# Operands of the tensor-engine warm-up matmuls in the gated cross-attention and FFN block

A Trainium2 kernel in raw Bass, reviewed for correctness before it was run.

## The reference

~~~python
import numpy as np
import jax
import jax.numpy as jnp
def _softmax(x, axis=-1):
    return jax.nn.softmax(x, axis=axis)
def _gelu(x):
    return jax.nn.gelu(x, approximate=True)
def _silu(x):
    return jax.nn.silu(x)
def _sigmoid(x):
    return jax.nn.sigmoid(x)
def _layernorm(x, axis=-1, eps=1e-05):
    m = jnp.mean(x, axis=axis, keepdims=True)
    v = jnp.var(x, axis=axis, keepdims=True)
    return (x - m) / jnp.sqrt(v + eps)
def _scatter_add(tgt, idx, src, axis=0):
    return tgt.at[idx].add(src)
def _segment_sum(src, seg, n):
    return jax.ops.segment_sum(src, seg, n)
kernel_name = 'mk_flamingo_gated_d1_seqx_r8_08dbc1'
def setup_inputs(seed: int=0):
    np.random.seed(seed)
    _w = jnp.asarray
    def _rec_inputs():
        import jax
        import jax.numpy as jnp
        _rk = jax.random.key(seed)
        x = 0.0001212 + 1 * jax.random.normal(jax.random.fold_in(_rk, 1), (8, 128, 512), jnp.float32)
        _lenS = 128 - jax.random.randint(jax.random.fold_in(_rk, 7), (8,), 0, max(1, 128 // 4) + 1, jnp.int32)
        _lenS2 = 128 - jax.random.randint(jax.random.fold_in(_rk, 8), (8,), 0, max(1, 128 // 4) + 1, jnp.int32)
        _ctx_4096P = jax.random.normal(jax.random.fold_in(_rk, 11), (8, 16, 512), jnp.float32)
        _ctx_4096c = jax.random.dirichlet(jax.random.fold_in(_rk, 511), 0.3 * jnp.ones((16,), jnp.float32), (8, 128))
        _ctx_4096t = jnp.einsum('bsk,bkd->bsd', _ctx_4096c, _ctx_4096P)
        _ctx_4096t = _ctx_4096t * jax.lax.rsqrt(jnp.mean(jnp.square(_ctx_4096t)) + 1e-12) * 0.953939
        ctx_4096 = -0.000125008 + 0.999885 * (_ctx_4096t + 0.3 * jax.random.normal(jax.random.fold_in(_rk, 611), (8, 128, 512), jnp.float32))
        _g = jax.random.normal(jax.random.fold_in(_rk, 9001), (2, 1), jnp.float32)
        _g = jnp.sign(_g) * jnp.maximum(jnp.abs(_g), 1.0) + (_g == 0) * 1.0
        g_xattn = _g[0]
        g_ffn = _g[1]
        return (x, ctx_4096, g_xattn, g_ffn)
    x, ctx_4096, g_xattn, g_ffn = _rec_inputs()
    def _L0_xattn_setup():
        import jax, jax.numpy as jnp
        import numpy as np
        N, C, S = (16, 64, 512)
        rng = jax.random.key(seed)
        k1, k2, k3 = jax.random.split(rng, 3)
        return {'key': jax.random.normal(k1, (N, C, S), dtype=jnp.float32), 'value': jax.random.normal(k2, (N, C, S), dtype=jnp.float32), 'query': jax.random.normal(k3, (N, C, S), dtype=jnp.float32)}
    _L0_xattn_all = _L0_xattn_setup()
    _L0_xattn_in = {k: v for k, v in _L0_xattn_all.items() if k in ()}
    del _L0_xattn_all
    def _L0_ffn_setup():
        import jax, jax.numpy as jnp
        import numpy as np
        HID, INT, LAT, NE, K = (512, 1024, 256, 8, 2)
        LN_EPS = 1e-05
        def _layernorm(x, gamma, beta):
            mu = jnp.mean(x, axis=-1, keepdims=True)
            var = jnp.var(x, axis=-1, keepdims=True)
            return (x - mu) * jax.lax.rsqrt(var + LN_EPS) * gamma + beta
        key = jax.random.key(seed)
        ks = jax.random.split(key, 8)
        s = lambda d: 1.0 / np.sqrt(d)
        return {'hidden_states': jax.random.normal(ks[0], (4, 256, HID), jnp.float32), 'gate_w': jax.random.normal(ks[1], (HID, NE), jnp.float32) * s(HID), 'up_w': jax.random.normal(ks[2], (HID, INT), jnp.float32) * s(HID), 'down_w': jax.random.normal(ks[3], (INT, HID), jnp.float32) * s(INT), 'fc1_w': jax.random.normal(ks[4], (HID, LAT), jnp.float32) * s(HID), 'fc2_w': jax.random.normal(ks[5], (LAT, HID), jnp.float32) * s(LAT), 'expert_w': jax.random.normal(ks[6], (LAT, LAT), jnp.float32), 'ln_gamma': jnp.ones((HID,), jnp.float32), 'ln_beta': jnp.zeros((HID,), jnp.float32)}
    _L0_ffn_all = _L0_ffn_setup()
    _L0_ffn_in = {k: v for k, v in _L0_ffn_all.items() if k in ('gate_w', 'up_w', 'down_w', 'fc1_w', 'fc2_w', 'expert_w', 'ln_gamma', 'ln_beta')}
    del _L0_ffn_all
    return {'x': x, 'ctx_4096': ctx_4096, 'g_xattn': g_xattn, 'g_ffn': g_ffn, 'L0_ffn_gate_w': _L0_ffn_in['gate_w'], 'L0_ffn_up_w': _L0_ffn_in['up_w'], 'L0_ffn_down_w': _L0_ffn_in['down_w'], 'L0_ffn_fc1_w': _L0_ffn_in['fc1_w'], 'L0_ffn_fc2_w': _L0_ffn_in['fc2_w'], 'L0_ffn_expert_w': _L0_ffn_in['expert_w'], 'L0_ffn_ln_gamma': _L0_ffn_in['ln_gamma'], 'L0_ffn_ln_beta': _L0_ffn_in['ln_beta']}
def reference(x, ctx_4096, g_xattn, g_ffn, L0_ffn_gate_w, L0_ffn_up_w, L0_ffn_down_w, L0_ffn_fc1_w, L0_ffn_fc2_w, L0_ffn_expert_w, L0_ffn_ln_gamma, L0_ffn_ln_beta):
    import jax
    import jax.numpy as jnp
    def _L0_xattn_ref(key, value, query):
        import jax, jax.numpy as jnp
        import numpy as np
        N, C, S = (16, 64, 512)
        KC = key.shape[1]
        sim = jnp.einsum('ncs,nds->ncd', key, query) * KC ** (-0.5)
        sim = jax.nn.softmax(sim, axis=1)
        context = jnp.einsum('ncd,nds->ncs', sim, value)
        return context
    def _L0_ffn_ref(hidden_states, gate_w, up_w, down_w, fc1_w, fc2_w, expert_w, ln_gamma, ln_beta):
        import jax, jax.numpy as jnp
        import numpy as np
        HID, INT, LAT, NE, K = (512, 1024, 256, 8, 2)
        LN_EPS = 1e-05
        def _layernorm(x, gamma, beta):
            mu = jnp.mean(x, axis=-1, keepdims=True)
            var = jnp.var(x, axis=-1, keepdims=True)
            return (x - mu) * jax.lax.rsqrt(var + LN_EPS) * gamma + beta
        logits = jnp.einsum('bsh,he->bse', hidden_states, gate_w)
        routing_weights, selected_experts = jax.lax.top_k(logits, K)
        h = jax.nn.relu(jnp.einsum('bsh,hi->bsi', hidden_states, up_w)) ** 2
        shared_out = jnp.einsum('bsi,ih->bsh', h, down_w)
        x_latent = jnp.einsum('bsh,hl->bsl', hidden_states, fc1_w)
        expert_out = jnp.einsum('bsl,lm->bsm', x_latent, expert_w)
        moe_out = expert_out * jnp.sum(routing_weights, axis=-1, keepdims=True)
        routed_out = jnp.einsum('bsl,lh->bsh', moe_out, fc2_w)
        return _layernorm(shared_out + routed_out, ln_gamma, ln_beta)
    x = x + jnp.tanh(g_xattn[0]) * _L0_xattn_ref(ctx_4096, ctx_4096, _layernorm(x, axis=-1))
    x = x + jnp.tanh(g_ffn[0]) * _L0_ffn_ref(_layernorm(x, axis=-1), L0_ffn_gate_w, L0_ffn_up_w, L0_ffn_down_w, L0_ffn_fc1_w, L0_ffn_fc2_w, L0_ffn_expert_w, L0_ffn_ln_gamma, L0_ffn_ln_beta)
    return x
_drawn_inputs = setup_inputs
def setup_inputs(seed=0):
    import zlib
    import numpy as np
    out = dict(_drawn_inputs(seed))
    spreads = {'L0_ffn_ln_gamma': (1.0, 0.2), 'L0_ffn_ln_beta': (0.0, 0.1)}
    factors = {}
    for name, (base, spread) in spreads.items():
        noise = np.random.default_rng([zlib.crc32(name.encode()), seed]).standard_normal(out[name].shape)
        drawn = base * np.exp(spread * noise) if base else spread * noise
        out[name] = jnp.asarray(drawn.astype(out[name].dtype))
    for name, factor in factors.items():
        out[name] = (out[name] * factor).astype(out[name].dtype)
    return out
~~~

## The kernel before

This version failed with a data race:

~~~text
RaceCondition: Single-core race (core 0)
WRITE(normed) without proper synchronization with prior op READ(normed) which is PE instruction #8, but this WRITE is only synchronized with PE instructions through #0.
Prior Instruction I-201 :  PE Matmult out=[dt.float32@up_bank0_set:[[512, 128], [1, 128]]] in=[dt.float32@normed_set:[[1024, 128], [1, 128]], dt.float32@normed_set:[[1024, 128], [1, 128]]] start_tensor_calc=True stop_tensor_calc=True tile_size=(128, 128) tile_position=(0, 0) 
Current Instruction I-1537 : DVE TensorScalarPtr wait:S[rstd_x_ready]>=1 out=[dt.float32@normed_set:[[1024, 128], [1, 512]]] in=[dt.float32@xs_set:[[4096, 128], [1, 512]], dt.float32@moments_x_set:[[4, 128], [1, 1]], dt.float32@rstd_x_set:[[2, 128], [1, 1]]] op0=AluOpType.subtract reverse0=False op1=AluOpType.mult reverse1=False apply_transpose=False is_tensor_scalar_addr=False is_scalar_tensor_tensor=False is_tensor_tensor_scan=False negate_second_output=False  update:S[q_ready]++1
~~~

~~~python
from contextlib import ExitStack
import concourse.bass as bass
from concourse import mybir
F32 = mybir.dt.float32
F32R = mybir.dt.float32r
ALU = mybir.AluOpType
ACT = mybir.ActivationFunctionType
AX = mybir.AxisListType
P = 128
PAIR = 2
EPS = 1e-5
RING = 6
WARM_UP = 8
def flamingo_block(nc, x, ctx_in, g_xattn, g_ffn, gate_w, up_w, down_w, fc1_w, fc2_w, expert_w,
                   ln_gamma, ln_beta, out):
    BATCH, TOK, HID = x.shape
    INNER = up_w.shape[1]
    LAT = fc1_w.shape[1]
    NE = gate_w.shape[1]
    KH = HID // P
    KI = INNER // P
    KL = LAT // P
    GROUPS = BATCH // PAIR
    GT = PAIR * TOK
    UPS = KI // PAIR
    HALF = HID // 2
    SCALE = float(TOK) ** -0.5
    assert TOK == P and HID == 512 and GT * PAIR == 512 and NE == 8
    assert KL * HID == KI // 2 * GT
    def nth(n, b):
        return PAIR * n + b + 1
    def is_first(g):
        return isinstance(g, int) and g == 0
    def is_second(g):
        return isinstance(g, int) and g == 1
    stack = ExitStack()
    with stack:
        def sb(name, shape, dt=F32):
            return stack.enter_context(nc.sbuf_tensor(name, shape, dt))
        def bank(name):
            return stack.enter_context(nc.psum_tensor(name, [P, 512], F32))
        def sem(name):
            return stack.enter_context(nc.semaphore(name))
        up_bank = [bank("up_bank0"), bank("up_bank1")]
        down_bank = [bank("down_bank0"), bank("down_bank1")]
        routed_banks = stack.enter_context(nc.psum_tensor("routed_banks", [P, 2, 512], F32))
        ctx_bank = bank("ctx_bank")
        tok_bank = bank("tok_bank")
        xs = sb("xs", [P, BATCH, HID])
        ctx = sb("ctx", [P, PAIR, HID])
        v_hi = sb("v_hi", [P, PAIR, HID], F32R)
        v_lo = sb("v_lo", [P, PAIR, HID], F32R)
        ctxT_hi = sb("ctxT_hi", [P, PAIR, KH, TOK], F32R)
        ctxT_lo = sb("ctxT_lo", [P, PAIR, KH, TOK], F32R)
        qT_hi = sb("qT_hi", [P, PAIR, KH, TOK], F32R)
        qT_lo = sb("qT_lo", [P, PAIR, KH, TOK], F32R)
        normed = sb("normed", [P, PAIR, HID])
        hT_hi = sb("hT_hi", [P, KH, GT], F32R)
        hT_lo = sb("hT_lo", [P, KH, GT], F32R)
        act2 = sb("act2", [P, 2, PAIR, GT])
        act2_hi = sb("act2_hi", [P, KI, GT], F32R)
        act2_lo = sb("act2_lo", [P, KI, GT], F32R)
        fc1T_hi, latW_hi = (act2_hi[:, at * KI // 2:(at + 1) * KI // 2, :].rearrange("p (l a) t -> p l (a t)", l=KL)
                            for at in range(2))
        fc1T_lo, latW_lo = (act2_lo[:, at * KI // 2:(at + 1) * KI // 2, :].rearrange("p (l a) t -> p l (a t)", l=KL)
                            for at in range(2))
        y = sb("y", [P, PAIR, HID])
        probs = sb("probs", [P, PAIR, TOK])
        probs_hi = sb("probs_hi", [P, PAIR, TOK], F32R)
        probs_lo = sb("probs_lo", [P, PAIR, TOK], F32R)
        raw = sb("raw", [P, RING, 1024])
        raw_expert = sb("raw_expert", [P, KL * LAT])
        up_hi = sb("up_hi", [P, UPS, KH, PAIR * P], F32R)
        up_lo = sb("up_lo", [P, UPS, KH, PAIR * P], F32R)
        down_hi = sb("down_hi", [P, KI, HID], F32R)
        down_lo = sb("down_lo", [P, KI, HID], F32R)
        W_hi = sb("W_hi", [P, KH, 2, HALF + NE], F32R)
        W_lo = sb("W_lo", [P, KH, 2, HALF + NE], F32R)
        expert_hi = sb("expert_hi", [P, KL, LAT], F32R)
        expert_lo = sb("expert_lo", [P, KL, LAT], F32R)
        fc2_hi = sb("fc2_hi", [P, KL, HID], F32R)
        fc2_lo = sb("fc2_lo", [P, KL, HID], F32R)
        gate = sb("gate", [P, KH, NE])
        gamma = sb("gamma", [P, HID])
        beta = sb("beta", [P, HID])
        gates = sb("gates", [P, 2])
        ident = sb("ident", [P, P])
        neg_half = sb("neg_half", [P, 1])
        LNS = ("x", "x1", "y")
        stats = {k: sb(f"stats_{k}", [P, PAIR, 6]) for k in LNS}
        moments = {k: sb(f"moments_{k}", [P, PAIR, 2]) for k in LNS}
        rstd = {k: sb(f"rstd_{k}", [P, PAIR, 1]) for k in LNS}
        neg_max = sb("neg_max", [P, PAIR, 1])
        exp_sum = sb("exp_sum", [P, PAIR, 1])
        exp_inv = sb("exp_inv", [P, PAIR, 1])
        row_max = sb("row_max", [P, PAIR, 1])
        top8 = sb("top8", [P, PAIR, 8])
        route = sb("route", [P, PAIR])
        x_loaded = [sem(f"x_loaded{b}") for b in range(PAIR)]
        ctx_loaded = [sem(f"ctx_loaded{b}") for b in range(PAIR)]
        gates_loaded = sem("gates_loaded")
        gate_loaded = sem("gate_loaded")
        affine_loaded = sem("affine_loaded")
        PIECES = ["fc1", "fc2", "up0", "up1", "up2", "up3"] + [f"down{j}" for j in range(UPS)]
        raw_loaded = {k: sem(f"{k}_loaded") for k in PIECES + ["expert"]}
        out_stored = sem("out_stored")
        waits_passed = sem("waits_passed")
        ident_zeroed = sem("ident_zeroed")
        ident_ready = sem("ident_ready")
        half_ready = sem("half_ready")
        warm_ready = sem("warm_ready")
        tanh_ready = sem("tanh_ready")
        affine_ready = sem("affine_ready")
        hi_ready = {k: sem(f"{k}_hi_ready") for k in PIECES[1:] + ["expert"]}
        lo_ready = {k: sem(f"{k}_lo_ready") for k in PIECES[1:] + ["expert"]}
        gate_hi_ready = sem("gate_hi_ready")
        gate_lo_ready = sem("gate_lo_ready")
        fc1T_made = sem("fc1T_made")
        fc1T_hi_ready = sem("fc1T_hi_ready")
        fc1T_lo_ready = sem("fc1T_lo_ready")
        latW_made = sem("latW_made")
        latW_hi_ready = sem("latW_hi_ready")
        latW_lo_ready = sem("latW_lo_ready")
        W_made = sem("W_made")
        W_hi_ready = sem("W_hi_ready")
        W_lo_ready = sem("W_lo_ready")
        stats_ready = {k: sem(f"stats_{k}_ready") for k in LNS}
        moments_ready = {k: sem(f"moments_{k}_ready") for k in LNS}
        var_ready = {k: sem(f"var_{k}_ready") for k in LNS}
        rstd_ready = {k: sem(f"rstd_{k}_ready") for k in LNS}
        q_ready = sem("q_ready")
        v_hi_ready = sem("v_hi_ready")
        v_lo_ready = sem("v_lo_ready")
        ctxT_made = sem("ctxT_made")
        ctxT_hi_ready = sem("ctxT_hi_ready")
        ctxT_lo_ready = sem("ctxT_lo_ready")
        qT_made = sem("qT_made")
        qT_hi_ready = sem("qT_hi_ready")
        qT_lo_ready = sem("qT_lo_ready")
        scores_made = sem("scores_made")
        row_max_ready = sem("row_max_ready")
        neg_max_ready = sem("neg_max_ready")
        exp_ready = sem("exp_ready")
        exp_inv_ready = sem("exp_inv_ready")
        probs_ready = sem("probs_ready")
        probs_hi_ready = sem("probs_hi_ready")
        probs_lo_ready = sem("probs_lo_ready")
        attended = sem("attended")
        x1_ready = sem("x1_ready")
        h_ready = sem("h_ready")
        hT_made = sem("hT_made")
        hT_hi_ready = sem("hT_hi_ready")
        hT_lo_ready = sem("hT_lo_ready")
        up_made = sem("up_made")
        relu_ready = sem("relu_ready")
        square_ready = sem("square_ready")
        act2_hi_ready = sem("act2_hi_ready")
        act2_lo_ready = sem("act2_lo_ready")
        top_ready = sem("top_ready")
        route_ready = sem("route_ready")
        routed_made = sem("routed_made")
        scaled_ready = sem("scaled_ready")
        down_made = sem("down_made")
        y_ready = sem("y_ready")
        x1_beta_ready = sem("x1_beta_ready")
        y_gamma_ready = sem("y_gamma_ready")
        out_ready = sem("out_ready")
        def flat(t, *at):
            v = t[(slice(None),) + at]
            return v.rearrange("p a b -> p (a b)") if len(v.shape) == 3 else v
        def slot(k, size):
            return raw[:, PIECES.index(k) % RING, 0:size]
        piece = {
            "fc1": (fc1_w.rearrange("(k p) l -> p k l", p=P), slot("fc1", KH * LAT), None, None),
            "expert": (expert_w.rearrange("(k p) l -> p k l", p=P), raw_expert[:],
                       flat(expert_hi), flat(expert_lo)),
            "fc2": (fc2_w.rearrange("(k p) n -> p k n", p=P), slot("fc2", KL * HID), flat(fc2_hi), flat(fc2_lo)),
        }
        for j in range(UPS):
            piece[f"up{j}"] = (up_w.rearrange("(k p) i -> p k i", p=P)[:, :, j * PAIR * P:(j + 1) * PAIR * P],
                               slot(f"up{j}", KH * PAIR * P), flat(up_hi, j), flat(up_lo, j))
            piece[f"down{j}"] = (down_w.rearrange("(k p) n -> p k n", p=P)[:, PAIR * j:PAIR * (j + 1), :],
                                 slot(f"down{j}", PAIR * HID), flat(down_hi, slice(PAIR * j, PAIR * (j + 1))),
                                 flat(down_lo, slice(PAIR * j, PAIR * (j + 1))))
        def f32(ap):
            return ap.bitcast(F32)
        def turned_ctx_bank(n, b):
            if is_second(n):
                return down_bank[b]
            return up_bank[0] if is_first(n) and b else ctx_bank
        def turned_q_bank(n, b):
            return up_bank[1] if is_first(n) and b else tok_bank
        def turned_h_bank(n, b):
            return ctx_bank if is_first(n) and b else tok_bank
        W_bank = [routed_banks[:, 0, :], routed_banks[:, 1, :], down_bank[0][:], down_bank[1][:]]
        def W_halves(t, c):
            return t[:, c, :, 0:HALF]
        def halves(ap):
            return ap.rearrange("p (a n) -> p a n", a=2)
        def tokens(b):
            return slice(b * TOK, (b + 1) * TOK)
        def wait_apart(engine, on, value):
            engine.wait_ge(on, value)
            engine.sem_inc(waits_passed, 1)
        block = stack.enter_context(nc.Block())
        @block.sync
        def _(sp):
            def load_x(n, b):
                if not is_first(n):
                    sp.wait_ge(stats_ready["x"], nth(n, b) - PAIR)
                sp.dma_start(xs[:, PAIR * n + b, :], x[PAIR * n + b]).then_inc(x_loaded[b], 16)
            def load_ctx(n, b):
                if not is_first(n):
                    sp.wait_ge(v_hi_ready, nth(n, b) - PAIR)
                    sp.wait_ge(v_lo_ready, nth(n, b) - PAIR)
                    sp.wait_ge(ctxT_made, nth(n, b) - PAIR)
                sp.dma_start(ctx[:, b, :], ctx_in[PAIR * n + b]).then_inc(ctx_loaded[b], 16)
            def load_piece(k):
                at = 0 if k == "expert" else PIECES.index(k)
                if at >= RING:
                    before = PIECES[at - RING]
                    if before == "fc1":
                        sp.wait_ge(fc1T_made, KL)
                    else:
                        sp.wait_ge(hi_ready[before], 1)
                        sp.wait_ge(lo_ready[before], 1)
                src, dst, _, _ = piece[k]
                sp.dma_start(dst.rearrange("p (k n) -> p k n", k=src.shape[1]), src).then_inc(raw_loaded[k], 16)
            def store(g, b):
                sp.wait_ge(out_ready, nth(g, b))
                sp.dma_start(out[PAIR * g + b], xs[:, PAIR * g + b, :]).then_inc(out_stored, 16)
            load_x(0, 0)
            load_ctx(0, 0)
            load_x(0, 1)
            load_ctx(0, 1)
            load_piece("fc1")
            for g_at, g_in in enumerate((g_xattn, g_ffn)):
                sp.dma_start(gates[:, g_at:g_at + 1], g_in.rearrange("(a d) -> a d", a=1).to_broadcast([P, 1])
                             ).then_inc(gates_loaded, 16)
            load_piece("expert")
            load_piece("fc2")
            load_piece("up0")
            for b in range(PAIR):
                load_ctx(1, b)
            load_piece("up1")
            for b in range(PAIR):
                load_x(1, b)
            sp.dma_start(gate[:], gate_w.rearrange("(k p) e -> p k e", p=P)).then_inc(gate_loaded, 16)
            load_piece("up2")
            for t, src in ((gamma, ln_gamma), (beta, ln_beta)):
                sp.dma_start(t[:], src.rearrange("(a d) -> a d", a=1).to_broadcast([P, HID])
                             ).then_inc(affine_loaded, 16)
            for k in PIECES[5:]:
                load_piece(k)
            with sp.Fori(0, GROUPS - 2) as g:
                for b in range(PAIR):
                    sp.wait_ge(stats_ready["x"], PAIR * g + b + 1 + PAIR)
                    sp.dma_start(xs[:, PAIR * g + 2 * PAIR + b, :], x[PAIR * g + 2 * PAIR + b]
                                 ).then_inc(x_loaded[b], 16)
                    load_ctx(g + 2, b)
                for b in range(PAIR):
                    store(g, b)
            for g in range(GROUPS - 2, GROUPS):
                for b in range(PAIR):
                    store(g, b)
            sp.wait_ge(out_stored, 16 * BATCH)
        @block.tensor
        def _(pe):
            def product(to, parts, first, last):
                mm = None
                for at, (a_hi, a_lo, b_hi, b_lo) in enumerate(parts):
                    begins, ends = first and at == 0, last and at == len(parts) - 1
                    pe.matmul(to, a_hi, b_hi, start=begins, stop=False)
                    pe.matmul(to, a_hi, b_lo, start=False, stop=False)
                    mm = pe.matmul(to, a_lo, b_hi, start=False, stop=ends)
                return mm
            def transposed(to, src, made):
                for k in range(KH):
                    mm = pe.transpose(to[:, k * P:(k + 1) * P], src[:, k * P:(k + 1) * P], ident[:])
                mm.then_inc(made, 1)
            def keep_warm(free_bank, count):
                for _ in range(count):
                    pe.matmul(free_bank[:, 0:P], normed[:, 0, 0:P], normed[:, 0, 0:P], start=True, stop=True)
            def transpose_ctx(n, b):
                pe.wait_ge(ctx_loaded[b], 16 * (n + 1))
                if is_second(n):
                    pe.wait_ge(exp_ready, nth(n, b) - PAIR)
                elif not is_first(n):
                    pe.wait_ge(ctxT_lo_ready if b else x1_ready, nth(n, b) - 1)
                transposed(turned_ctx_bank(n, b), ctx[:, b, :], ctxT_made)
            def transpose_q(n, b):
                pe.wait_ge(q_ready, nth(n, b))
                if not is_first(n):
                    pe.wait_ge(qT_lo_ready if b else hT_lo_ready, nth(n, b) - 1)
                transposed(turned_q_bank(n, b), normed[:, b, :], qT_made)
            def scores(n, b):
                pe.wait_ge(qT_lo_ready, nth(n, b))
                pe.wait_ge(ctxT_lo_ready, nth(n, b))
                if not isinstance(n, int) or n > 1:
                    pe.wait_ge(y_ready, nth(n, b) - 2 * PAIR)
                elif n == 1:
                    pe.wait_ge(W_lo_ready, 3 + b)
                product(down_bank[b][:, 0:TOK],
                        [(qT_hi[:, b, k, :], qT_lo[:, b, k, :], ctxT_hi[:, b, k, :], ctxT_lo[:, b, k, :])
                         for k in range(KH)], True, True).then_inc(scores_made, 1)
            def attend(n, b):
                pe.wait_ge(probs_lo_ready, nth(n, b))
                pe.wait_ge(v_lo_ready, nth(n, b))
                pe.wait_ge(v_hi_ready, nth(n, b))
                if b:
                    pe.wait_ge(x1_ready, nth(n, b) - 1)
                elif is_second(n):
                    pe.wait_ge(hT_lo_ready, PAIR)
                else:
                    pe.wait_ge(ctxT_lo_ready, nth(n, b) + 1)
                product(ctx_bank[:], [(probs_hi[:, b, :], probs_lo[:, b, :], v_hi[:, b, :], v_lo[:, b, :])],
                        True, True).then_inc(attended, 1)
            def transpose_h(n, b):
                pe.wait_ge(h_ready, nth(n, b))
                if b and is_first(n):
                    pe.wait_ge(x1_ready, nth(n, b))
                elif b:
                    pe.wait_ge(hT_lo_ready, nth(n, b) - 1)
                else:
                    pe.wait_ge(qT_lo_ready, nth(n, b) + 1)
                transposed(turned_h_bank(n, b), normed[:, b, :], hT_made)
            def transpose_fc1(c):
                pe.wait_ge(raw_loaded["fc1"], 16)
                for k in range(KH):
                    mm = pe.transpose(routed_banks[:, c, k * P:(k + 1) * P],
                                      raw[:, 0, k * LAT + c * P:k * LAT + (c + 1) * P], ident[:])
                mm.then_inc(fc1T_made, 1)
            def fc1_expert(c):
                pe.wait_ge(fc1T_lo_ready, KL)
                pe.wait_ge(qT_lo_ready if c else ctxT_lo_ready, PAIR)
                pe.wait_ge(hi_ready["expert"], 1)
                pe.wait_ge(lo_ready["expert"], 1)
                product(up_bank[c][:],
                        [(expert_hi[:, k, c * P:(c + 1) * P], expert_lo[:, k, c * P:(c + 1) * P],
                          fc1T_hi[:, k, :], fc1T_lo[:, k, :]) for k in range(KL)], True, True
                        ).then_inc(latW_made, 1)
            def make_W(c):
                pe.wait_ge(latW_lo_ready, KL)
                pe.wait_ge(hi_ready["fc2"], 1)
                pe.wait_ge(lo_ready["fc2"], 1)
                if c >= 2:
                    pe.wait_ge(ctxT_lo_ready, nth(1, c - 2))
                product(W_bank[c],
                        [(latW_hi[:, k, c * P:(c + 1) * P], latW_lo[:, k, c * P:(c + 1) * P],
                          fc2_hi[:, k, :], fc2_lo[:, k, :]) for k in range(KL)], True, True
                        ).then_inc(W_made, 1)
            def up(g, j):
                if j == 0:
                    pe.wait_ge(hT_lo_ready, nth(g, PAIR - 1))
                if not is_first(g) or j >= 2:
                    pe.wait_ge(relu_ready, UPS * g + j + 1 - 2)
                elif j == 0:
                    pe.wait_ge(latW_lo_ready, KL)
                pe.wait_ge(hi_ready[f"up{j}"], 1)
                pe.wait_ge(lo_ready[f"up{j}"], 1)
                for c in range(PAIR):
                    mm = product(up_bank[j % 2][:, c * GT:(c + 1) * GT],
                                 [(up_hi[:, j, k, c * P:(c + 1) * P], up_lo[:, j, k, c * P:(c + 1) * P],
                                   hT_hi[:, k, :], hT_lo[:, k, :]) for k in range(KH)], True, True)
                mm.then_inc(up_made, 1)
            def routed(g, b):
                if b == 0:
                    pe.wait_ge(W_lo_ready, KH)
                    pe.wait_ge(gate_lo_ready, 1)
                if b or not is_first(g):
                    pe.wait_ge(scaled_ready, nth(g, b) - 1)
                for a, size in enumerate((HALF + NE, HALF)):
                    mm = product(routed_banks[:, a, 0:size],
                                 [(hT_hi[:, k, tokens(b)], hT_lo[:, k, tokens(b)],
                                   W_hi[:, k, a, 0:size], W_lo[:, k, a, 0:size]) for k in range(KH)], True, True)
                mm.then_inc(routed_made, 1)
            def down(g, b, half, scores_read=None):
                if half == 0:
                    pe.wait_ge(exp_ready, scores_read)
                for j in range(half * UPS // 2, (half + 1) * UPS // 2):
                    pe.wait_ge(act2_lo_ready, UPS * g + j + 1)
                    pe.wait_ge(hi_ready[f"down{j}"], 1)
                    pe.wait_ge(lo_ready[f"down{j}"], 1)
                    mm = product(down_bank[b][:],
                                 [(act2_hi[:, i, tokens(b)], act2_lo[:, i, tokens(b)],
                                   down_hi[:, i, :], down_lo[:, i, :]) for i in range(PAIR * j, PAIR * (j + 1))],
                                 j == 0, j == UPS - 1)
                if half == 1:
                    mm.then_inc(down_made, 1)
            def both(g):
                n = g + 1
                up(g, 0)
                if not is_first(g):
                    transpose_ctx(n, 0)
                up(g, 1)
                if not is_first(g):
                    transpose_ctx(n, 1)
                up(g, 2)
                up(g, 3)
                transpose_q(n, 0)
                routed(g, 0)
                transpose_q(n, 1)
                scores(n, 0)
                routed(g, 1)
                scores(n, 1)
                attend(n, 0)
                down(g, 0, 0, nth(n, 0))
                attend(n, 1)
                down(g, 0, 1)
                transpose_h(n, 0)
                down(g, 1, 0, nth(n, 1))
                transpose_h(n, 1)
                down(g, 1, 1)
            pe.wait_ge(warm_ready, 1)
            keep_warm(up_bank[0], WARM_UP)
            pe.wait_ge(ident_ready, 1)
            transpose_ctx(0, 0)
            transpose_q(0, 0)
            transpose_ctx(0, 1)
            transpose_fc1(0)
            transpose_q(0, 1)
            scores(0, 0)
            transpose_fc1(1)
            scores(0, 1)
            pe.wait_ge(qT_lo_ready, PAIR)
            keep_warm(tok_bank, 2)
            attend(0, 0)
            fc1_expert(0)
            attend(0, 1)
            fc1_expert(1)
            transpose_ctx(1, 0)
            transpose_ctx(1, 1)
            transpose_h(0, 0)
            make_W(0)
            make_W(1)
            transpose_h(0, 1)
            make_W(2)
            make_W(3)
            both(0)
            with pe.Fori(1, GROUPS - 1) as g:
                both(g)
            g = GROUPS - 1
            for j in range(UPS):
                up(g, j)
            for b in range(PAIR):
                routed(g, b)
                pe.wait_ge(y_ready, nth(g, b) - PAIR)
                down(g, b, 0, BATCH)
                down(g, b, 1)
        @block.scalar
        def _(act):
            def copied(to, src, ready):
                act.activation(to, src, ACT.Identity).then_inc(ready, 1)
            def split_hi(k):
                act.wait_ge(raw_loaded[k], 16)
                copied(piece[k][2], piece[k][1], hi_ready[k])
            def ctxT_hi_part(n, b):
                act.wait_ge(ctxT_made, nth(n, b))
                if not is_first(n):
                    act.wait_ge(scores_made, nth(n, b) - PAIR)
                copied(flat(ctxT_hi, b), turned_ctx_bank(n, b)[:], ctxT_hi_ready)
            def qT_hi_part(n, b):
                act.wait_ge(qT_made, nth(n, b))
                if not is_first(n):
                    act.wait_ge(scores_made, nth(n, b) - PAIR)
                copied(flat(qT_hi, b), turned_q_bank(n, b)[:], qT_hi_ready)
            def v_hi_part(n, b):
                act.wait_ge(ctx_loaded[b], 16 * (n + 1))
                if not is_first(n):
                    act.wait_ge(attended, nth(n, b) - PAIR)
                copied(v_hi[:, b, :], ctx[:, b, :], v_hi_ready)
            def exponentials(n, b):
                act.wait_ge(neg_max_ready, nth(n, b))
                if not is_first(n):
                    act.wait_ge(probs_lo_ready, nth(n, b) - PAIR)
                act.activation(probs[:, b, :], down_bank[b][:, 0:TOK], ACT.Exp, bias=neg_max[:, b, :], scale=SCALE,
                               accum_out=exp_sum[:, b, :]).then_inc(exp_ready, 1)
            def hT_hi_part(n, b):
                act.wait_ge(hT_made, nth(n, b))
                if not is_first(n):
                    act.wait_ge(routed_made, nth(n, b) - PAIR)
                copied(hT_hi[:, :, tokens(b)], turned_h_bank(n, b)[:].rearrange("p (k t) -> p k t", k=KH),
                       hT_hi_ready)
            def relu(g, j):
                at = act2[:, j % 2, :, :].rearrange("p a t -> p (a t)")
                act.wait_ge(up_made, UPS * g + j + 1)
                if not is_first(g) or j >= 2:
                    act.wait_ge(act2_lo_ready, UPS * g + j + 1 - 2)
                act.activation(at, up_bank[j % 2][:], ACT.Relu).then_inc(relu_ready, 1)
            def square(g, j):
                at = act2[:, j % 2, :, :].rearrange("p a t -> p (a t)")
                act.wait_ge(relu_ready, UPS * g + j + 1)
                if j == 0 and not is_first(g):
                    act.wait_ge(down_made, PAIR * g)
                act.activation(flat(act2_hi, slice(PAIR * j, PAIR * (j + 1))), at, ACT.Square
                               ).then_inc(act2_hi_ready, 1)
                act.wait_ge(act2_hi_ready, UPS * g + j + 1)
                act.activation(at, at, ACT.Square).then_inc(square_ready, 1)
            def scaled(g, b):
                act.wait_ge(routed_made, nth(g, b))
                act.wait_ge(route_ready, nth(g, b))
                if not is_first(g):
                    act.wait_ge(out_ready, nth(g, b) - PAIR)
                act.activation(halves(y[:, b, :]), routed_banks[:, :, 0:HALF], ACT.Identity, scale=route[:, b:b + 1]
                               ).then_inc(scaled_ready, 1)
            def fc1T_hi_part(c):
                act.wait_ge(fc1T_made, c + 1)
                copied(fc1T_hi[:, c, :], routed_banks[:, c, :], fc1T_hi_ready)
            def latW_hi_part(c):
                act.wait_ge(latW_made, c + 1)
                copied(latW_hi[:, c, :], up_bank[c][:], latW_hi_ready)
            def both(g):
                n = g + 1
                relu(g, 0)
                if not is_first(g):
                    ctxT_hi_part(n, 0)
                square(g, 0)
                if is_first(g):
                    split_hi("down1")
                else:
                    v_hi_part(n, 0)
                relu(g, 1)
                if not is_first(g):
                    ctxT_hi_part(n, 1)
                square(g, 1)
                if is_first(g):
                    split_hi("down2")
                else:
                    v_hi_part(n, 1)
                relu(g, 2)
                square(g, 2)
                if is_first(g):
                    split_hi("down3")
                relu(g, 3)
                qT_hi_part(n, 0)
                square(g, 3)
                scaled(g, 0)
                qT_hi_part(n, 1)
                exponentials(n, 0)
                scaled(g, 1)
                exponentials(n, 1)
                hT_hi_part(n, 0)
                hT_hi_part(n, 1)
            ctxT_hi_part(0, 0)
            qT_hi_part(0, 0)
            ctxT_hi_part(0, 1)
            v_hi_part(0, 0)
            qT_hi_part(0, 1)
            v_hi_part(0, 1)
            fc1T_hi_part(0)
            act.wait_ge(gates_loaded, 32)
            act.activation(gates[:], gates[:], ACT.Tanh).then_inc(tanh_ready, 1)
            split_hi("expert")
            exponentials(0, 0)
            fc1T_hi_part(1)
            split_hi("fc2")
            exponentials(0, 1)
            split_hi("up0")
            latW_hi_part(0)
            split_hi("up1")
            latW_hi_part(1)
            hT_hi_part(0, 0)
            ctxT_hi_part(1, 0)
            ctxT_hi_part(1, 1)
            split_hi("up2")
            hT_hi_part(0, 1)
            v_hi_part(1, 0)
            split_hi("up3")
            v_hi_part(1, 1)
            for c in range(KH):
                act.wait_ge(W_made, c + 1)
                copied(W_halves(W_hi, c), halves(W_bank[c]), W_hi_ready)
            split_hi("down0")
            act.wait_ge(affine_loaded, 32)
            act.wait_ge(tanh_ready, 1)
            for t in (gamma, beta):
                act.activation(t[:], t[:], ACT.Identity, scale=gates[:, 1:2]).then_inc(affine_ready, 1)
            both(0)
            with act.Fori(1, GROUPS - 1) as g:
                both(g)
            g = GROUPS - 1
            for j in range(UPS):
                relu(g, j)
                square(g, j)
            for b in range(PAIR):
                scaled(g, b)
        @block.vector
        def _(dve):
            def rest(to, whole, hi, ready):
                dve.tensor_tensor(to, whole, f32(hi), ALU.subtract).then_inc(ready, 1)
            def layernorm_stats(k, src, g, b):
                dve.bn_stats(stats[k][:, b, :], src).then_inc(stats_ready[k], 1)
                wait_apart(dve, stats_ready[k], nth(g, b))
                dve.bn_aggr(moments[k][:, b, :], stats[k][:, b, :]).then_inc(moments_ready[k], 1)
                dve.wait_ge(moments_ready[k], nth(g, b))
                dve.tensor_scalar(rstd[k][:, b, :], moments[k][:, b, 1:2], EPS, None, ALU.add
                                  ).then_inc(var_ready[k], 1)
            def q_stats(n, b):
                wait_apart(dve, x_loaded[b], 16 * (n + 1))
                layernorm_stats("x", xs[:, PAIR * n + b, :], n, b)
            def make_q(n, b):
                dve.wait_ge(rstd_ready["x"], nth(n, b))
                if not is_first(n):
                    dve.wait_ge(hT_made, nth(n, b) - PAIR)
                dve.tensor_scalar(normed[:, b, :], xs[:, PAIR * n + b, :], moments["x"][:, b, 0:1],
                                  rstd["x"][:, b, :], ALU.subtract, ALU.mult).then_inc(q_ready, 1)
            def ctxT_lo_part(n, b):
                dve.wait_ge(ctxT_hi_ready, nth(n, b))
                rest(flat(ctxT_lo, b), turned_ctx_bank(n, b)[:], flat(ctxT_hi, b), ctxT_lo_ready)
            def qT_lo_part(n, b):
                dve.wait_ge(qT_hi_ready, nth(n, b))
                rest(flat(qT_lo, b), turned_q_bank(n, b)[:], flat(qT_hi, b), qT_lo_ready)
            def score_max(n, b):
                dve.wait_ge(scores_made, nth(n, b))
                dve.tensor_reduce(row_max[:, b, :], down_bank[b][:, 0:TOK], AX.X, ALU.max).then_inc(row_max_ready, 1)
                dve.wait_ge(row_max_ready, nth(n, b))
                dve.tensor_scalar(neg_max[:, b, :], row_max[:, b, :], -SCALE, None, ALU.mult
                                  ).then_inc(neg_max_ready, 1)
            def make_probs(n, b):
                dve.wait_ge(exp_ready, nth(n, b))
                dve.reciprocal(exp_inv[:, b, :], exp_sum[:, b, :]).then_inc(exp_inv_ready, 1)
                dve.wait_ge(exp_inv_ready, nth(n, b))
                if is_first(n):
                    dve.wait_ge(tanh_ready, 1)
                dve.tensor_scalar(probs[:, b, :], probs[:, b, :], exp_inv[:, b, :], gates[:, 0:1],
                                  ALU.mult, ALU.mult).then_inc(probs_ready, 1)
                dve.wait_ge(probs_ready, nth(n, b))
                if not is_first(n):
                    dve.wait_ge(attended, nth(n, b) - PAIR)
                dve.tensor_copy(probs_hi[:, b, :], probs[:, b, :]).then_inc(probs_hi_ready, 1)
                dve.wait_ge(probs_hi_ready, nth(n, b))
                rest(probs_lo[:, b, :], probs[:, b, :], probs_hi[:, b, :], probs_lo_ready)
            def add_attended(n, b):
                at = xs[:, PAIR * n + b, :]
                dve.wait_ge(attended, nth(n, b))
                dve.tensor_tensor(at, at, ctx_bank[:], ALU.add).then_inc(x1_ready, 1)
            def x1_stats(n, b):
                wait_apart(dve, x1_ready, nth(n, b))
                layernorm_stats("x1", xs[:, PAIR * n + b, :], n, b)
            def make_x1(n, b):
                add_attended(n, b)
                x1_stats(n, b)
            def make_h(n, b):
                dve.wait_ge(rstd_ready["x1"], nth(n, b))
                dve.wait_ge(qT_made, nth(n, b))
                dve.tensor_scalar(normed[:, b, :], xs[:, PAIR * n + b, :], moments["x1"][:, b, 0:1],
                                  rstd["x1"][:, b, :], ALU.subtract, ALU.mult).then_inc(h_ready, 1)
            def hT_lo_part(n, b):
                dve.wait_ge(hT_hi_ready, nth(n, b))
                rest(hT_lo[:, :, tokens(b)], turned_h_bank(n, b)[:].rearrange("p (k t) -> p k t", k=KH),
                     hT_hi[:, :, tokens(b)], hT_lo_ready)
            def square_lo_part(g, j):
                src = act2[:, j % 2, :, :].rearrange("p a t -> p (a t)")
                hi = flat(act2_hi, slice(PAIR * j, PAIR * (j + 1)))
                lo = flat(act2_lo, slice(PAIR * j, PAIR * (j + 1)))
                dve.wait_ge(square_ready, UPS * g + j + 1)
                if j == 0 and not is_first(g):
                    dve.wait_ge(down_made, PAIR * g)
                rest(lo, src, hi, act2_lo_ready)
            def router_weight(g, b):
                wait_apart(dve, routed_made, nth(g, b))
                dve.max(top8[:, b, :], routed_banks[:, 0, HALF:HALF + NE]).then_inc(top_ready, 1)
                dve.wait_ge(top_ready, nth(g, b))
                if not is_first(g):
                    dve.wait_ge(scaled_ready, nth(g, b) - PAIR)
                dve.tensor_reduce(route[:, b:b + 1], top8[:, b, 0:2], AX.X, ALU.add).then_inc(route_ready, 1)
            def make_y(g, b):
                dve.wait_ge(down_made, nth(g, b))
                dve.wait_ge(scaled_ready, nth(g, b))
                dve.tensor_tensor(y[:, b, :], y[:, b, :], down_bank[b][:], ALU.add).then_inc(y_ready, 1)
                dve.wait_ge(y_ready, nth(g, b))
                layernorm_stats("y", y[:, b, :], g, b)
            def make_out(g, b):
                at = xs[:, PAIR * g + b, :]
                if is_first(g) and b == 0:
                    dve.wait_ge(affine_ready, 2)
                dve.scalar_tensor_tensor(out=y[:, b, :], in0=y[:, b, :], scalar=moments["y"][:, b, 0:1],
                                         in1=gamma[:], op0=ALU.subtract, op1=ALU.mult).then_inc(y_gamma_ready, 1)
                dve.wait_ge(y_gamma_ready, nth(g, b))
                dve.wait_ge(x1_beta_ready, nth(g, b))
                dve.wait_ge(rstd_ready["y"], nth(g, b))
                dve.scalar_tensor_tensor(out=at, in0=y[:, b, :], scalar=rstd["y"][:, b, :], in1=at,
                                         op0=ALU.mult, op1=ALU.add).then_inc(out_ready, 1)
            def fc1T_lo_part(c):
                dve.wait_ge(fc1T_hi_ready, c + 1)
                rest(fc1T_lo[:, c, :], routed_banks[:, c, :], fc1T_hi[:, c, :], fc1T_lo_ready)
            def latW_lo_part(c):
                dve.wait_ge(latW_hi_ready, c + 1)
                rest(latW_lo[:, c, :], up_bank[c][:], latW_hi[:, c, :], latW_lo_ready)
            def both(g):
                n = g + 1
                if not is_first(g):
                    q_stats(n, 0)
                    ctxT_lo_part(n, 0)
                square_lo_part(g, 0)
                make_q(n, 0)
                if not is_first(g):
                    q_stats(n, 1)
                    ctxT_lo_part(n, 1)
                square_lo_part(g, 1)
                make_q(n, 1)
                square_lo_part(g, 2)
                qT_lo_part(n, 0)
                square_lo_part(g, 3)
                router_weight(g, 0)
                qT_lo_part(n, 1)
                score_max(n, 0)
                make_probs(n, 0)
                router_weight(g, 1)
                score_max(n, 1)
                make_probs(n, 1)
                make_x1(n, 0)
                make_h(n, 0)
                make_x1(n, 1)
                make_h(n, 1)
                hT_lo_part(n, 0)
                make_y(g, 0)
                hT_lo_part(n, 1)
                make_out(g, 0)
                make_y(g, 1)
                make_out(g, 1)
            dve.memset(normed[:, 0, 0:P], 0.0).then_inc(warm_ready, 1)
            q_stats(0, 0)
            make_q(0, 0)
            q_stats(0, 1)
            ctxT_lo_part(0, 0)
            make_q(0, 1)
            qT_lo_part(0, 0)
            ctxT_lo_part(0, 1)
            qT_lo_part(0, 1)
            score_max(0, 0)
            fc1T_lo_part(0)
            make_probs(0, 0)
            score_max(0, 1)
            fc1T_lo_part(1)
            make_probs(0, 1)
            make_x1(0, 0)
            latW_lo_part(0)
            make_h(0, 0)
            add_attended(0, 1)
            latW_lo_part(1)
            x1_stats(0, 1)
            hT_lo_part(0, 0)
            make_h(0, 1)
            ctxT_lo_part(1, 0)
            ctxT_lo_part(1, 1)
            hT_lo_part(0, 1)
            q_stats(1, 0)
            q_stats(1, 1)
            for c in range(KH):
                dve.wait_ge(W_hi_ready, c + 1)
                rest(W_halves(W_lo, c), halves(W_bank[c]), W_halves(W_hi, c), W_lo_ready)
            dve.wait_ge(gate_loaded, 16)
            dve.tensor_copy(W_hi[:, :, 0, HALF:HALF + NE], gate[:]).then_inc(gate_hi_ready, 1)
            dve.wait_ge(gate_hi_ready, 1)
            rest(W_lo[:, :, 0, HALF:HALF + NE], gate[:], W_hi[:, :, 0, HALF:HALF + NE], gate_lo_ready)
            both(0)
            with dve.Fori(1, GROUPS - 1) as g:
                both(g)
            g = GROUPS - 1
            for j in range(UPS):
                square_lo_part(g, j)
            for b in range(PAIR):
                router_weight(g, b)
            for b in range(PAIR):
                make_y(g, b)
                make_out(g, b)
        @block.gpsimd
        def _(pool):
            def split_lo(k):
                pool.wait_ge(hi_ready[k], 1)
                pool.tensor_tensor(piece[k][3], piece[k][1], f32(piece[k][2]), ALU.subtract
                                   ).then_inc(lo_ready[k], 1)
            def inverse_root(k, g, b):
                pool.wait_ge(var_ready[k], nth(g, b))
                pool.tensor_tensor(rstd[k][:, b, :], rstd[k][:, b, :], neg_half[:], ALU.pow
                                   ).then_inc(rstd_ready[k], 1)
            def v_lo_part(n, b):
                pool.wait_ge(v_hi_ready, nth(n, b))
                pool.tensor_tensor(v_lo[:, b, :], ctx[:, b, :], f32(v_hi[:, b, :]), ALU.subtract
                                   ).then_inc(v_lo_ready, 1)
            def add_beta(n, b):
                pool.wait_ge(h_ready, nth(n, b))
                if is_first(n) and b == 0:
                    pool.wait_ge(affine_ready, 2)
                at = xs[:, PAIR * n + b, :]
                pool.tensor_tensor(at, at, beta[:], ALU.add).then_inc(x1_beta_ready, 1)
            def both(g):
                n = g + 1
                if not is_first(g):
                    inverse_root("x", n, 0)
                    v_lo_part(n, 0)
                    inverse_root("x", n, 1)
                    v_lo_part(n, 1)
                inverse_root("x1", n, 0)
                inverse_root("x1", n, 1)
                add_beta(n, 0)
                inverse_root("y", g, 0)
                add_beta(n, 1)
                inverse_root("y", g, 1)
            pool.memset(neg_half[:], -0.5).then_inc(half_ready, 1)
            pool.memset(ident[:], 0.0).then_inc(ident_zeroed, 1)
            pool.wait_ge(ident_zeroed, 1)
            pool.affine_select(out=ident[:], in_=ident[:], compare_op=ALU.not_equal, fill=1.0, base=0,
                               pattern=[[-1, P]], channel_multiplier=1).then_inc(ident_ready, 1)
            pool.wait_ge(half_ready, 1)
            inverse_root("x", 0, 0)
            inverse_root("x", 0, 1)
            v_lo_part(0, 0)
            v_lo_part(0, 1)
            split_lo("expert")
            split_lo("fc2")
            inverse_root("x1", 0, 0)
            split_lo("up0")
            inverse_root("x1", 0, 1)
            split_lo("up1")
            split_lo("up2")
            inverse_root("x", 1, 0)
            inverse_root("x", 1, 1)
            split_lo("up3")
            for j in range(UPS):
                split_lo(f"down{j}")
            v_lo_part(1, 0)
            v_lo_part(1, 1)
            add_beta(0, 0)
            add_beta(0, 1)
            both(0)
            with pool.Fori(1, GROUPS - 1) as g:
                both(g)
            g = GROUPS - 1
            for b in range(PAIR):
                inverse_root("y", g, b)
_INS = ["x", "ctx_4096", "g_xattn", "g_ffn", "L0_ffn_gate_w", "L0_ffn_up_w", "L0_ffn_down_w", "L0_ffn_fc1_w",
        "L0_ffn_fc2_w", "L0_ffn_expert_w", "L0_ffn_ln_gamma", "L0_ffn_ln_beta"]
def kernel(**inputs):
    import numpy as _np
    import concourse.bacc as _bacc
    from concourse import mybir as _mybir
    from concourse.bass_utils import run_bass_kernel_spmd as _run
    nc = _bacc.Bacc("TRN2", target_bir_lowering=False, num_devices=1)
    arrays, args = {}, []
    for name in _INS:
        a = _np.ascontiguousarray(inputs[name])
        arrays[f"in_{name}_dram"] = a
        args.append(nc.dram_tensor(f"in_{name}_dram", a.shape, _mybir.dt.from_np(a.dtype), kind="ExternalInput").ap())
    shape = inputs["x"].shape
    args.append(nc.dram_tensor("out_dram", shape, _mybir.dt.float32, kind="ExternalOutput").ap())
    flamingo_block(nc, *args)
    r = _run(nc, [arrays], core_ids=[0])
    return r.results[0]["out_dram"]
~~~

## The change

The tensor engine runs throwaway matmuls before the first transposes, and again before the first attention product, so that its clock is already up when the real work arrives. This version stops feeding them from `normed`, which the vector engine fills with the first normalised query early on. The first batch now reads a zeroed half of `probs`, which is not needed until the first softmax. The second batch reads the constant identity matrix.

~~~diff
--- before.py
+++ after.py
@@ -277,11 +277,11 @@
             def transposed(to, src, made):
                 for k in range(KH):
                     mm = pe.transpose(to[:, k * P:(k + 1) * P], src[:, k * P:(k + 1) * P], ident[:])
                 mm.then_inc(made, 1)
-            def keep_warm(free_bank, count):
+            def keep_warm(on, free_bank, count):
                 for _ in range(count):
-                    pe.matmul(free_bank[:, 0:P], normed[:, 0, 0:P], normed[:, 0, 0:P], start=True, stop=True)
+                    pe.matmul(free_bank[:, 0:P], on, on, start=True, stop=True)
             def transpose_ctx(n, b):
                 pe.wait_ge(ctx_loaded[b], 16 * (n + 1))
                 if is_second(n):
                     pe.wait_ge(exp_ready, nth(n, b) - PAIR)
@@ -411,9 +411,9 @@
                 down(g, 1, 0, nth(n, 1))
                 transpose_h(n, 1)
                 down(g, 1, 1)
             pe.wait_ge(warm_ready, 1)
-            keep_warm(up_bank[0], WARM_UP)
+            keep_warm(probs[:, 0, :], up_bank[0], WARM_UP)
             pe.wait_ge(ident_ready, 1)
             transpose_ctx(0, 0)
             transpose_q(0, 0)
             transpose_ctx(0, 1)
@@ -422,9 +422,9 @@
             scores(0, 0)
             transpose_fc1(1)
             scores(0, 1)
             pe.wait_ge(qT_lo_ready, PAIR)
-            keep_warm(tok_bank, 2)
+            keep_warm(ident[:], tok_bank, 2)
             attend(0, 0)
             fc1_expert(0)
             attend(0, 1)
             fc1_expert(1)
@@ -718,9 +718,9 @@
                 hT_lo_part(n, 1)
                 make_out(g, 0)
                 make_y(g, 1)
                 make_out(g, 1)
-            dve.memset(normed[:, 0, 0:P], 0.0).then_inc(warm_ready, 1)
+            dve.memset(probs[:, 0, :], 0.0).then_inc(warm_ready, 1)
             q_stats(0, 0)
             make_q(0, 0)
             q_stats(0, 1)
             ctxT_lo_part(0, 0)
~~~

## The check

The check is the build for the chip, then a run in the instruction-level simulator with its race detector on. The run must end, and the outputs must be finite and agree with the reference within bounds. The ways it can end:

A. it passes
B. a data race: two accesses to the same memory (SBUF, PSUM or DRAM) that nothing orders, a PSUM bank conflict among them
C. a semaphore race: a wait that different increments can meet, or an increment or clear that is not ordered with a wait and can change what the wait sees
D. deadlock or hang: instructions wait on each other for ever, whether the build finds the cycle, the simulator stops, or the run times out
E. NaN or inf turns up in an output or on the way
F. wrong values: finite, but they differ from the reference by more than the check allows
G. a read of memory that was never written or still holds another tile's data, or an access out of bounds
H. the build refuses the kernel: no space, an operand or instruction that the hardware rules do not allow, or a check of the builder such as low-precision accumulation
I. the chip stops the program with an error

## The review, before the run

**`probs[:, 0, :]`, the new warm-up operand.** The writers are the DVE memset (`dve.memset(probs[:, 0, :], 0.0).then_inc(warm_ready, 1)`), then ACT in `exponentials(0, 0)`, then DVE in `make_probs(0, 0)`. The new reader is PE, eight matmuls behind `pe.wait_ge(warm_ready, 1)`, so read-after-write is ordered.

The risk is write-after-read: ACT must not overwrite the tile while PE still reads it. ACT waits `neg_max_ready` >= 1. DVE raises that only after `scores_made` >= 1, and PE raises `scores_made` on the last matmul of `scores(0, 0)`, behind all eight warm-up matmuls in its program. The Trainium skill's page "TensorE: Matmul & The Clock Gate" says matmuls complete in program order, so the chain PE → DVE → ACT covers them. It also orders the memset before the ACT write.

**`normed`, the buffer of the reported race.** No warm-up matmul reads it now. `make_q(0, b)` is its first writer. `make_h(0, 0)` overwrites it after `qT_made` >= 1. `make_q(n, b)` waits `hT_made` >= nth - 2 from n = 1 on. All PE readers are the counted transposes.

**`ident`.** Pool writes it twice, then raises `ident_ready`. PE waits for that before the first transpose, and nobody writes it later.

**Banks under the warm-ups.**
- `up_bank[0]` has no earlier reader. Its next use, `transpose_ctx(0, 1)`, is on PE.
- `tok_bank` held q(0,0). `pe.wait_ge(qT_lo_ready, PAIR)` means DVE has read it, and ACT read it before DVE. `transpose_h(0, 0)` follows on PE.

**Shape, dtype and call sites.** `probs[:, 0, :]` and `ident[:]` are both [128, 128] F32, like the old slice. Both calls of `keep_warm` pass the new argument. The tile is zeroed, so there is no unwritten read. The products are overwritten by later `start` writes and never consumed.

The earlier run stopped at the first `make_q`, so the rest needs a trace too.

**Startup.**
- `fc1_expert` waits `ctxT_lo_ready` or `qT_lo_ready` >= 2 for the up banks.
- `make_W(2)` and `make_W(3)` wait `ctxT_lo_ready` >= 3 and 4, because the down banks hold ctx(1, b).
- `scores(1, b)` waits `W_lo_ready` >= 3 + b.
- The fc1T and latW views inside `act2_hi` and `act2_lo` are read by PE before `up(0, 0)`. The first `square` waits `relu_ready` from `relu(0, 0)`, which waits `up_made`, so the reuse is ordered.

**Raw ring.** down0 to down3 reuse the slots of fc1, fc2, up0 and up1. They wait `fc1T_made` >= 2 or the matching hi and lo semaphores. Every slot holds 1024 elements.

**Loop, g = 1, 2, n = g + 1.**
- `up(g, 0)` waits relu 4g - 1, which is `relu(g-1, 2)`, the last reader of `up_bank[0]`.
- `scores(n, b)` waits `y_ready` nth - 4, which is `make_y(n-2, b)`.
- `transpose_ctx(n, 0)` waits `x1_ready` 2n.
- `transpose_q(n, 0)` waits `hT_lo_ready` 2n.
- `routed(g, 0)` waits `scaled_ready` 2g, and `scaled` itself follows the DVE max through `route_ready`.

In the last group `down(3, b)` waits `y_ready` 5 + b and `exp_ready` 8. All these counts are reached.

**DMA semaphores.** A second load on `x_loaded[b]` waits `stats_ready`. One on `ctx_loaded[b]` waits `v_hi_ready`, `v_lo_ready` and `ctxT_made`. No wait can be met by a later transfer. `out_stored` ends at 8 × 16 = 128.

**Deadlock.** SP issues the group g + 2 loads before it stores group g, and the loads wait only on group g + 1 work. Pool's `split_lo` chain waits only on ACT pieces whose inputs are loaded earlier. No cycle found.

**Numerics.** Scores lie as [query, ctx], so the free-axis softmax matches `axis=1`. Folding fc1·expert·fc2 is legal because the route is a per-token scalar. Hi/lo three-term products keep near-fp32 accuracy. Unwritten W columns (second half, 256:264) are never read.

The place deserving the least trust is the transitive PE → DVE → ACT ordering on `probs`, together with the long schedule that the earlier run never reached. Both hold under the trace.

Chances: A 0.86, B 0.05, C 0.01, D 0.02, E 0.01, F 0.03, G 0.01, H 0.005, I 0.005.

Forecast: A.

## The result

The version passed the check.

## Why

**The earlier race.** The first version stopped at "WRITE(normed) without proper synchronization with prior op READ(normed)". The write was a DVE instruction with `wait:S[rstd_x_ready]>=1`, which is `make_q(0, 0)`. The read was a PE matmul into `up_bank0`, which is a warm-up. The `rstd_x_ready` chain runs through the x load, DVE and Pool. PE does not appear in it, so DVE could overwrite `normed` while PE was still reading.

**The new first operand.** Only the first half of `probs` is zeroed, and the same half is read. These links order it:
- `dve.memset(probs[:, 0, :], 0.0).then_inc(warm_ready, 1)` and `pe.wait_ge(warm_ready, 1)` put the write before the reads.
- The next writer is ACT in `exponentials(0, 0)`, behind `act.wait_ge(neg_max_ready, nth(n, b))`, value 1.
- DVE raises that count only after `dve.wait_ge(scores_made, nth(n, b))` in `score_max(0, 0)`.
- PE raises `scores_made` in `scores(0, 0)`, which stands after all eight warm-ups in PE's program.

The first overwrite of the operand therefore depends on later PE work. The first overwrite of `normed` did not.

**The second batch.** `keep_warm(ident[:], tok_bank, 2)` reads a tile that Pool finishes before `ident_ready`, which PE has already awaited, and nothing writes it again. In `tok_bank`, `pe.wait_ge(qT_lo_ready, PAIR)` covers the DVE read of q(0, 0), and that read follows the ACT read. The next writer, `transpose_h(0, 0)`, is also on PE.

This call was not the reported fault. In the old code, `make_h(0, 0)` overwrites `normed` only after `add_attended(0, 0)` on the same engine has waited for `attended`. PE raises that after the second warm-up. By reading, the old operand was ordered there; a version that changes only the first call was not run.

**Slips that would have broken it (none of them run).**
- Passing `probs[:, 0, :]` to the second call as well. ACT may write `probs` as soon as `scores(0, 0)` has been reduced, and PE has no wait on `exp_ready` or the probs semaphores before that call. This would be a new race.
- Leaving the memset on `normed`. PE would read `probs` before any write to it.
- Passing `ident[:]` to the first call, which stands before `pe.wait_ge(ident_ready, 1)`. PE could read while Pool is still filling it.

**Values.** Both scratch results are finite: zeros first, then the product of the identity with itself. The later products into these banks open with `start`, and the later transposes overwrite. No instruction reads the scratch between.

**What the evidence settles.** The failing run and the passing run differ only in these operands and the memset, so the pair shows that the reported race is gone. The pass also covers the rest of the schedule for this shape and these inputs, a part on which the earlier failure said nothing. It does not show that each remaining wait is needed, how much numerical margin remains, or whether the warm-ups save time.

## On a chip

The pass leaves open whether eight zero matmuls and two identity matmuls raise the tensor engine's clock in time. The Trainium skill's page "TensorE: Matmul & The Clock Gate" ties the rate to a free-running activity window of about 3.4 µs, so the benefit varies from run to run. Nothing shown measures it, and nothing shown compares the F32R hi/lo splits on a chip with the simulator's.

## The review in hindsight

The forecast was right. The deciding step was to look past the read-after-write on the new operand and ask who overwrites it next: "the chain PE → DVE → ACT covers them." The review built that chain from `neg_max_ready`, `scores_made` and PE's program order, which is the kind of path the failed version lacked.

It also saw that the earlier run stopped at the first `make_q`, so later code had not been vouched for, and it traced the loop with counts. Those counts hold, for example relu 4g - 1 and `y_ready` 5 + b.

One sentence is loose: "The tile is zeroed, so there is no unwritten read" fits `probs` but not `ident`, which the review covers in its own paragraph.

## What to carry to other kernels

When a scratch or warm-up instruction borrows a buffer, find the next writer of that buffer and check that its waits, or an explicit drain, lead back to the completion of the borrowing read, or of a later instruction on the same engine that cannot complete before that read, as a later matmul on PE cannot; an increment on a trailing nop, with no covering wait or drain of that engine before it, does not show that the read is done. A semaphore on the fill protects only the read; it does not protect the later overwrite. When one helper is called at several points, check the operand at each call, since a tile that is free at one point may already be in use at the next. After a run that stopped early at a race, trace the rest as if it had never been checked.
